# A change to a kernel

A Trainium2 kernel in Tile. Each change is traced through the code before it is run; then its result is given, and at the end why.

## The inputs

The reference program's inputs, by name, type and shape:

~~~text
x: float32 [2, 1024, 256]
cond_1024: float32 [2, 256]
L0_cond_Wx: float32 [256, 1024]
L0_cond_Wh: float32 [256, 1024]
L0_cond_b: float32 [1024]
L1_cond_W_router: float32 [8, 512]
L1_cond_router_bias: float32 [8]
L1_cond_s_w1: float32 [2, 512, 256]
L1_cond_s_w3: float32 [2, 512, 256]
L1_cond_s_w2: float32 [2, 256, 512]
L1_cond_r_w1: float32 [8, 256, 256]
L1_cond_r_w2: float32 [8, 256, 256]
~~~

## The kernel

This version passes the check below.

~~~python
from collections import deque
from contextlib import ExitStack
import concourse.bass as bass
import concourse.tile as tile
from concourse import mybir
from concourse.masks import make_identity
from concourse._compat import with_exitstack
F32 = mybir.dt.float32
BF16 = mybir.dt.bfloat16
AF = mybir.ActivationFunctionType
ALU = mybir.AluOpType
AX = mybir.AxisListType
PSUM = bass.MemoryType.PSUM
P = 128
N = 2
T = 1024
D = 256
K = D // P
Q = 4
ROWS = P // Q
TB = ROWS // N
E = 8
HR = 256
NS = 2
HS = 512
TOP_K = 2
GROUPS = [128] * 7 + [64] * 2
FILL_BANKS = 3
ROOM = 4
OUT_SCALE = 1.0 / (NS + TOP_K)
RSQRT2 = 0.7071067811865476
BLOCKS = [(0, 0, 0, 128), (0, 1, 0, 64), (1, 0, 0, 128), (0, 1, 64, 128), (1, 1, 0, 128)]
class Fill:
    def __init__(self):
        self.pe, self.act, self.dve = deque(), deque(), deque()
        self.step = 0
        self.banks = FILL_BANKS
    def add(self, queue, cost, fn, lag):
        queue.append((self.step + lag, cost, fn))
    def to_act(self, cost, fn, lag=0):
        self.add(self.act, cost, fn, lag)
    def to_dve(self, cost, fn, lag=1):
        self.add(self.dve, cost, fn, lag)
    def run(self, queue, budget):
        while queue and queue[0][0] <= self.step and queue[0][1] <= budget:
            _, cost, fn = queue.popleft()
            budget -= cost
            fn()
    def run_pe(self, count):
        done = 0
        while done < count and self.pe and self.pe[0][0] <= self.banks:
            opens, fn = self.pe.popleft()
            self.banks -= opens
            fn()
            done += 1
        return done
    def let_go(self):
        self.banks += 1
@with_exitstack
def lstm_moe_kernel(
    ctx: ExitStack,
    tc: tile.TileContext,
    xT: bass.AP,
    condT: bass.AP,
    wx: bass.AP,
    wh: bass.AP,
    b: bass.AP,
    wrT: bass.AP,
    rbias: bass.AP,
    s_w1T: bass.AP,
    s_w3T: bass.AP,
    s_w2T: bass.AP,
    r_w1T: bass.AP,
    r_w2T: bass.AP,
    out: bass.AP,
):
    nc = tc.nc
    const = ctx.enter_context(tc.tile_pool(name="const", bufs=1))
    wx_sb = const.tile([P, K, 4 * D], F32, name="wx_sb")
    wh_sb = const.tile([P, K, 4 * D], F32, name="wh_sb")
    cond_sb = const.tile([P, K, N], F32, name="cond_sb")
    xT_sb = const.tile([P, K, T, N], F32, name="xT_sb")
    b_sb = const.tile([P, 4 * D], F32, name="b_sb")
    one_sb = const.tile([P, ROWS], F32, name="one_sb")
    nc.vector.memset(b_sb, 0.0)
    nc.vector.memset(one_sb, 0.0)
    nc.vector.memset(one_sb[0:1, :], 1.0)
    xT_v = xT.rearrange("(k p) t n -> p k t n", p=P)
    nc.sync.dma_start(out=b_sb[0:1, :], in_=b)
    nc.sync.dma_start(out=cond_sb, in_=condT.rearrange("(k p) n -> p k n", p=P))
    for k in range(K):
        nc.sync.dma_start(out=wx_sb[:, k, :], in_=wx[k * P : (k + 1) * P, :])
        nc.scalar.dma_start(out=wh_sb[:, k, :], in_=wh[k * P : (k + 1) * P, :])
    for q in range(4):
        for k in range(K):
            cols = slice(q * T // 4, (q + 1) * T // 4)
            nc.sync.dma_start(out=xT_sb[:, k, cols, :], in_=xT_v[:, k, cols, :])
    wr_sb = const.tile([P, 2 * K, E], F32, name="wr_sb")
    rb_sb = const.tile([P, E], F32, name="rb_sb")
    w1_sb = const.tile([P, K, NS * HS], F32, name="w1_sb")
    w3_sb = const.tile([P, K, NS * HS], F32, name="w3_sb")
    w2_sb = const.tile([P, NS * HS // P, D], F32, name="w2_sb")
    r1_sb = const.tile([P, K, E * HR], F32, name="r1_sb")
    r2_sb = const.tile([P, E * HR // P, D], F32, name="r2_sb")
    nc.sync.dma_start(out=wr_sb, in_=wrT.rearrange("(k p) e -> p k e", p=P))
    nc.sync.dma_start(out=rb_sb, in_=rbias.to_broadcast([P, E]))
    nc.sync.dma_start(out=w1_sb, in_=s_w1T.rearrange("(k p) f -> p k f", p=P))
    nc.sync.dma_start(out=w3_sb, in_=s_w3T.rearrange("(k p) f -> p k f", p=P))
    nc.sync.dma_start(out=w2_sb, in_=s_w2T.rearrange("(c p) d -> p c d", p=P))
    nc.sync.dma_start(out=r1_sb, in_=r_w1T.rearrange("(k p) f -> p k f", p=P))
    nc.sync.dma_start(out=r2_sb, in_=r_w2T.rearrange("(c p) d -> p c d", p=P))
    SHARED = OUT_SCALE / NS
    ident = const.tile([P, P], F32, name="ident")
    make_identity(nc, ident)
    ident_s = const.tile([P, P], F32, name="ident_s")
    nc.vector.tensor_scalar(ident_s, ident, 1.0 / SHARED, None, ALU.mult)
    rev = const.tile([P, E], F32, name="rev")
    nc.gpsimd.iota(
        rev,
        pattern=[[-1, E]],
        base=E,
        channel_multiplier=0,
        allow_small_or_imprecise_dtypes=True,
    )
    x2T = const.tile([P, K, T, N], F32, name="x2T")
    gates_ps = ctx.enter_context(tc.tile_pool(name="gates_ps", bufs=2, space=PSUM))
    fill_ps = ctx.enter_context(tc.tile_pool(name="fill_ps", bufs=FILL_BANKS, space=PSUM))
    stepp = ctx.enter_context(tc.tile_pool(name="step", bufs=3))
    stepsp = ctx.enter_context(tc.tile_pool(name="steps", bufs=2))
    hidden = ctx.enter_context(tc.tile_pool(name="hidden", bufs=1))
    work = ctx.enter_context(tc.tile_pool(name="work", bufs=3))
    route = ctx.enter_context(tc.tile_pool(name="route", bufs=2))
    fill = Fill()
    busy_ps = ctx.enter_context(tc.tile_pool(name="busy_ps", bufs=1, space=PSUM))
    busy_w = const.tile([P, P], BF16, name="busy_w")
    busy_x = const.tile([P, 512], BF16, name="busy_x")
    nc.vector.memset(busy_w, 1.0)
    nc.vector.memset(busy_x, 1.0)
    busy = busy_ps.tile([P, 512], F32, name="busy")
    cond_lg = const.tile([P, E], F32, name="cond_lg")
    x2 = x2T.rearrange("p k t n -> p k (t n)")
    out_tn = out.rearrange("n t d -> t n d")
    def condition_scores():
        cond_b = const.tile([P, K, P // N, N], F32, name="cond_b")
        nc.vector.tensor_copy(
            cond_b, cond_sb.unsqueeze(2).to_broadcast([P, K, P // N, N])
        )
        lg = fill_ps.tile([P, 2, 256], F32, name="ps_f")[:, :, :E]
        for k in range(K):
            nc.tensor.matmul(
                lg[:, 0, :], cond_b[:, k].rearrange("p s n -> p (s n)"), wr_sb[:, K + k, :],
                start=(k == 0), stop=(k == K - 1),
            )
        nc.vector.tensor_copy(cond_lg, lg[:, 0, :])
    def experts(t0, S):
        W = N * S
        NT = W // P
        mov = [x2[:, k, N * t0 : N * t0 + W] for k in range(K)]
        st = {}
        def lhs(k, i):
            return toks(mov[k], i)
        def toks(a, i):
            return a[:, i * P : (i + 1) * P]
        def scores(i):
            if i == 0:
                st["lg"] = fill_ps.tile([P, 2, 256], F32, name="ps_f")[:, :, :E]
            for k in range(K):
                nc.tensor.matmul(
                    st["lg"][:, i, :], lhs(k, i), wr_sb[:, k, :],
                    start=(k == 0), stop=(k == K - 1),
                )
            if i == NT - 1:
                fill.to_dve(0.2, add_condition)
        def big(name):
            return route.tile([P, NT, E], F32, name=name)
        def small(name):
            return route.tile([P, NT], F32, name=name)
        def wide(a):
            return a.unsqueeze(2).to_broadcast([P, NT, E])
        def add_condition():
            st["z"] = big("z")
            nc.vector.tensor_add(
                st["z"], st["lg"][:, :NT, :], cond_lg.unsqueeze(1).to_broadcast([P, NT, E])
            )
            fill.let_go()
            fill.to_act(0.25, squash, lag=1)
        def squash():
            st["s"] = big("s")
            nc.scalar.activation(st["s"], st["z"], AF.Sigmoid)
            for fn in choose():
                fill.to_dve(0.18, fn)
        def choose():
            s = st["s"]
            rev_w = rev.unsqueeze(1).to_broadcast([P, NT, E])
            ops = []
            sel0 = big("sel")
            ops.append(lambda: nc.vector.tensor_tensor(
                sel0, s, rb_sb.unsqueeze(1).to_broadcast([P, NT, E]), ALU.add))
            sel = sel0
            hots = []
            for j in range(TOP_K):
                m, eq, pos = small(f"m{j}"), big(f"eq{j}"), big(f"pos{j}")
                first, hot = small(f"first{j}"), big(f"hot{j}")
                ops.append(lambda m=m, sel=sel: nc.vector.tensor_reduce(m, sel, AX.X, ALU.max))
                ops.append(lambda eq=eq, sel=sel, m=m: nc.vector.tensor_tensor(
                    eq, sel, wide(m), ALU.is_equal))
                ops.append(lambda pos=pos, eq=eq: nc.vector.tensor_tensor(pos, eq, rev_w, ALU.mult))
                ops.append(lambda first=first, pos=pos: nc.vector.tensor_reduce(
                    first, pos, AX.X, ALU.max))
                ops.append(lambda hot=hot, pos=pos, first=first: nc.vector.tensor_tensor(
                    hot, pos, wide(first), ALU.is_equal))
                hots.append(hot)
                if j + 1 < TOP_K:
                    left = big(f"left{j}")
                    ops.append(lambda left=left, hot=hot, sel=sel: nc.vector.scalar_tensor_tensor(
                        left, hot, -3.0e38, sel, ALU.mult, ALU.add))
                    sel = left
            hot, picked = big("hot"), big("picked")
            den, ok, den_e, rec = small("den"), small("ok"), small("den_e"), small("rec")
            rec_ok, even = small("rec_ok"), small("even")
            scaled, evened, gate = big("scaled"), big("evened"), big("gate")
            st["gate"] = gate
            g = OUT_SCALE / 2
            ops += [
                lambda: nc.vector.tensor_add(hot, hots[0], hots[1]),
                lambda: nc.vector.tensor_mul(picked, hot, s),
                lambda: nc.vector.tensor_reduce(den, picked, AX.X, ALU.add),
                lambda: nc.vector.tensor_scalar(ok, den, 1e-9, None, ALU.is_gt),
                lambda: nc.vector.tensor_scalar(den_e, den, 1e-9, None, ALU.add),
                lambda: nc.vector.reciprocal(rec, den_e),
                lambda: nc.vector.scalar_tensor_tensor(rec_ok, rec, g, ok, ALU.mult, ALU.mult),
                lambda: nc.vector.tensor_scalar(
                    even, ok, -g / TOP_K, g / TOP_K, ALU.mult, ALU.add),
                lambda: nc.vector.tensor_tensor(scaled, picked, wide(rec_ok), ALU.mult),
                lambda: nc.vector.tensor_tensor(evened, hot, wide(even), ALU.mult),
                lambda: nc.vector.tensor_add(gate, scaled, evened),
            ]
            return ops
        def up_product(ps, half, w, c, k):
            nc.tensor.matmul(
                ps[:, half, :W], w[:, k, c * P : (c + 1) * P], mov[k],
                start=(k == 0), stop=(k == K - 1), skip_group_check=True,
            )
        def shared_up(c, i):
            if i == 0:
                if c == 0:
                    st["h_s"] = hidden.tile([P, NS * HS // P, N * P], F32, name="h_s")
                st["up"] = fill_ps.tile([P, 2, 256], F32, name="ps_f")
            up_product(st["up"], i // K, w3_sb if i // K else w1_sb, c, i % K)
            if i == 2 * K - 1:
                ps = st["up"]
                fill.to_act(0.4, lambda: shared_act(c, ps))
        def shared_act(c, ps):
            sg = work.tile([P, N * P], F32, name="sg")
            nc.scalar.activation(sg[:, :W], ps[:, 0, :W], AF.Sigmoid)
            y = work.tile([P, N * P], F32, name="y")
            fill.to_dve(0.4, lambda: nc.vector.tensor_mul(y[:, :W], ps[:, 0, :W], sg[:, :W]))
            fill.to_dve(0.4, lambda: shared_gate(c, ps, y))
        def shared_gate(c, ps, y):
            nc.vector.tensor_mul(st["h_s"][:, c, :W], ps[:, 1, :W], y[:, :W])
            fill.let_go()
        def routed_up(c2, i):
            if i == 0:
                if c2 == 0:
                    st["h_r"] = hidden.tile([P, E * HR // P, N * P], F32, name="h_r")
                st["up"] = fill_ps.tile([P, 2, 256], F32, name="ps_f")
            up_product(st["up"], i // K, r1_sb, 2 * c2 + i // K, i % K)
            if i == 2 * K - 1:
                ps = st["up"]
                fill.to_act(0.65, lambda: routed_act(c2, ps))
        def routed_act(c2, ps):
            er = work.tile([P, 2, N * P], F32, name="er")
            nc.scalar.activation(er[:, :, :W], ps[:, :, :W], AF.Erf, scale=RSQRT2)
            for half in range(2):
                fill.to_dve(0.45, lambda half=half: routed_gate(c2, half, ps, er))
        def routed_gate(c2, half, ps, er):
            nc.vector.scalar_tensor_tensor(
                st["h_r"][:, 2 * c2 + half, :W], er[:, half, :W], 1.0, ps[:, half, :W],
                ALU.add, ALU.mult,
            )
            if half:
                fill.let_go()
        def shared_down(i, c):
            if c < 0:
                st["down"] = fill_ps.tile([P, 2, 256], F32, name="ps_f")
                x_kqj = st["down"][:, 0, :].rearrange("p (q k j) -> p k q j", q=Q, k=K)
                for k in range(K):
                    nc.tensor.matmul(
                        x_kqj[:, k], lhs(k, i), ident_s,
                        start=(k == 0), stop=False, skip_group_check=True,
                    )
                return
            last = c == NS * HS // P - 1
            nc.tensor.matmul(
                st["down"][:, 0, :], toks(st["h_s"][:, c, :], i), w2_sb[:, c, :],
                start=False, stop=last, skip_group_check=True,
            )
            if last:
                ps = st["down"]
                fill.to_dve(0.45, lambda: begin_sum(i, ps))
        def begin_sum(i, ps):
            st["acc", i] = work.tile([P, D], F32, name="acc")
            nc.vector.tensor_scalar(st["acc", i], ps[:, 0, :], SHARED, None, ALU.mult)
            fill.let_go()
        def routed_down(i, e2, j):
            if j == 0:
                st["down"] = fill_ps.tile([P, 2, 256], F32, name="ps_f")
            ps, half, h = st["down"], j // (HR // P), j % (HR // P)
            c = (2 * e2 + half) * (HR // P) + h
            nc.tensor.matmul(
                ps[:, half, :], toks(st["h_r"][:, c, :], i), r2_sb[:, c, :],
                start=(h == 0), stop=(h == HR // P - 1), skip_group_check=True,
            )
            if j == 2 * (HR // P) - 1:
                for half in range(2):
                    fill.to_dve(0.5, lambda half=half: add_expert(i, 2 * e2 + half, ps[:, half, :]))
        def add_expert(i, e, ps):
            acc = st["acc", i]
            nc.vector.scalar_tensor_tensor(
                acc, ps, st["gate"][:, i, e : e + 1], acc, ALU.mult, ALU.add
            )
            if e % 2:
                fill.let_go()
            if e == E - 1:
                t = t0 + i * (P // N)
                nc.sync.dma_start(out=out_tn[t : t + P // N], in_=acc)
        units = [(int(i == 0), lambda i=i: scores(i)) for i in range(NT)]
        for c in range(NS * HS // P):
            units += [(int(i == 0), lambda c=c, i=i: shared_up(c, i)) for i in range(2 * K)]
        for c2 in range(E * HR // P // 2):
            units += [(int(i == 0), lambda c2=c2, i=i: routed_up(c2, i)) for i in range(2 * K)]
        for i in range(NT):
            units += [
                (int(c < 0), lambda i=i, c=c: shared_down(i, c))
                for c in range(-1, NS * HS // P)
            ]
            for e2 in range(E // 2):
                units += [
                    (int(j == 0), lambda i=i, e2=e2, j=j: routed_down(i, e2, j))
                    for j in range(2 * (HR // P))
                ]
        fill.pe.extend(units)
    SLOT = K * ROWS
    DIAG = SLOT + N
    hs, diags = [], []
    for i in range(2):
        flat = const.tile([P, TB * DIAG], F32, name=f"h{i}")
        nc.gpsimd.memset(flat, 0.0)
        hs.append(flat[:, : TB * SLOT].rearrange("p (u k r) -> p u k r", k=K, r=ROWS))
        diags.append(flat.rearrange("p (u s) -> p u s", s=DIAG)[:, :, :SLOT])
    def h_at(t):
        return hs[t // TB % 2][:, t % TB]
    def h_cols(t):
        u = t % TB
        return h_at(t)[:, :, N * u : N * (u + 1)]
    def project(ps, grp, k):
        for m in range(K):
            for q in range(Q):
                cols = slice(q * D + m * P, q * D + (m + 1) * P)
                nc.tensor.matmul(
                    ps[m][q * ROWS : (q + 1) * ROWS],
                    one_sb if k < 0 else xT_sb[:, k, grp * TB : (grp + 1) * TB, :],
                    b_sb[:, cols] if k < 0 else wx_sb[:, k, cols],
                    start=(k < 0),
                    stop=False,
                    skip_group_check=True,
                )
    def gates_tile():
        tiles = [gates_ps.tile([P, 2, P], F32, name=f"ps{m}") for m in range(K)]
        return [[a[:, i] for a in tiles] for i in range(2)]
    def residual(grp, u0, u1):
        t0 = grp * TB - 1
        nc.gpsimd.tensor_add(
            x2T[:, :, t0 + u0 : t0 + u1, :],
            xT_sb[:, :, t0 + u0 : t0 + u1, :],
            diags[grp % 2][:, u0:u1].rearrange("p u (k r) -> p k u r", r=ROWS)[:, :, :, :N],
        )
    ends, e0 = {}, 0
    for S in GROUPS:
        ends[e0 + S - 1] = (e0, S)
        e0 += S
    assert e0 == T
    nc.vector.tensor_copy(h_cols(0), cond_sb)
    zero = const.tile([P, TB, K, N], F32, name="zero")
    nc.vector.memset(zero, 0.0)
    def results():
        flat = stepsp.tile([P, TB, K, 9 * N], F32, name="results")
        sgm = flat[:, :, :, : 6 * N].rearrange("p u m (a n z) -> p u m a n z", n=N, z=2)
        gf = flat[:, :, :, 6 * N : 8 * N].rearrange("p u m (n z) -> p u m n z", z=2)
        for m in range(K):
            nc.scalar.activation(sgm[:, :, m, 0, :, 0], zero[:, :, m], AF.Copy)
        return sgm, gf, flat[:, :, :, 8 * N :]
    nxt_results = results()
    c_prev = [stepp.tile([P, N, 2], F32, name=f"c{m}") for m in range(K)]
    for m in range(K):
        nc.vector.memset(c_prev[m], 0.0)
    nxt, nxt_turned = gates_tile()
    for k in range(-1, K):
        project(nxt, 0, k)
    condition_scores()
    due = 0
    for t in range(T):
        fill.step = t
        grp, u = divmod(t, TB)
        if u == 0:
            ps, turned = nxt, nxt_turned
            sgm, gf, tnh = nxt_results
        for k, m, c0, c1 in BLOCKS:
            for q in range(Q):
                nc.tensor.matmul(
                    ps[m][q * ROWS : (q + 1) * ROWS][:, c0:c1],
                    h_at(t)[:, k, :],
                    wh_sb[:, k, q * D + m * P + c0 : q * D + m * P + c1],
                    start=False,
                    stop=(u == TB - 1 and k == K - 1),
                    skip_group_check=True,
                )
        ahead = t + TB < T and u in (1, 6, 11)
        if ahead:
            if u == 1:
                nxt, nxt_turned = gates_tile()
            project(nxt, grp + 1, u // 5 - 1)
        left = max(1, due - t)
        done = fill.run_pe(-(-len(fill.pe) // left))
        for _ in range(ROOM - 2 * done - 2 * ahead):
            nc.tensor.matmul(busy, busy_w, busy_x, start=True, stop=True, skip_group_check=True)
        rows = slice(N * u, N * (u + 1))
        gT = [turned[m].rearrange("p (a r) -> p a r", r=ROWS) for m in range(K)]
        c_new = [stepp.tile([P, N, 2], F32, name=f"c{m}") for m in range(K)]
        seen = [stepp.tile([P, N], F32, name=f"seen{m}") for m in range(K)]
        def transpose(m):
            nc.vector.transpose(turned[m], ps[m])
        def squash(m):
            nc.scalar.activation(sgm[:, u, m, :, :, 1], gT[m][:, 0:3, rows], AF.Sigmoid)
            nc.scalar.activation(gf[:, u, m, :, 0], gT[m][:, 3, rows], AF.Tanh)
        def forget(m):
            nc.vector.tensor_mul(gf[:, u, m, :, 1], sgm[:, u, m, 1, :, 1], c_prev[m][:, :, 1])
        def cell(m):
            nc.vector.tensor_copy(seen[m], gf[:, u, m, :, 0])
            nc.vector.tensor_tensor_scan(
                c_new[m].rearrange("p n z -> p (n z)"),
                sgm[:, u, m, 0].rearrange("p n z -> p (n z)"),
                gf[:, u, m].rearrange("p n z -> p (n z)"),
                0.0, ALU.mult, ALU.add,
            )
        def squash_cell(m):
            nc.scalar.activation(tnh[:, u, m], c_new[m][:, :, 1], AF.Tanh)
        def output(m):
            nc.vector.tensor_mul(h_cols(t + 1)[:, m], sgm[:, u, m, 2, :, 1], tnh[:, u, m])
        for fn in (transpose, squash):
            for m in range(K):
                fn(m)
        for m in range(K):
            forget(m)
            cell(m)
            squash_cell(m)
        for m in range(K):
            output(m)
        if u == TB // 2 and t + TB < T:
            nxt_results = results()
        else:
            fill.run(fill.act, 1.0)
        c_prev = c_new
        if u == TB - 1:
            residual(grp, int(grp == 0 or t - TB in ends), TB)
        if t in ends:
            residual(grp + 1, 0, 1)
            if t == T - 1:
                drain(fill)
            t0, S = ends[t]
            experts(t0, S)
            due = t + S
        if u == TB // 2 and t > TB:
            met = stepp.tile([P, 1], F32, name="met")
            nc.vector.tensor_copy(met, x2T[:, 0, t - u - 2, :1])
        fill.run(fill.dve, 0.5)
    drain(fill)
def drain(fill):
    while fill.pe or fill.act or fill.dve:
        fill.step += 1
        fill.run_pe(4)
        fill.run(fill.act, 100.0)
        fill.run(fill.dve, 100.0)
def kernel(
    x,
    cond_1024,
    L0_cond_Wx,
    L0_cond_Wh,
    L0_cond_b,
    L1_cond_W_router,
    L1_cond_router_bias,
    L1_cond_s_w1,
    L1_cond_s_w3,
    L1_cond_s_w2,
    L1_cond_r_w1,
    L1_cond_r_w2,
):
    import numpy as np
    import concourse.bacc as bacc
    from concourse.bass_utils import run_bass_kernel_spmd
    def units(w):
        w = np.asarray(w)
        return w.reshape(Q, K, ROWS, -1).swapaxes(0, 1).reshape(w.shape)
    def gates(w):
        w = np.asarray(w)
        return w.reshape(-1, 4, Q, K, ROWS).transpose(0, 2, 3, 1, 4).reshape(w.shape)
    def up(w):
        return units(np.asarray(w).transpose(2, 0, 1).reshape(D, -1))
    def down(w):
        return np.asarray(w).transpose(0, 2, 1).reshape(-1, D)
    wr = np.asarray(L1_cond_W_router).T
    ins = {
        "xT": units(np.asarray(x).transpose(2, 1, 0)),
        "condT": units(np.asarray(cond_1024).T),
        "wx": gates(units(L0_cond_Wx)),
        "wh": gates(units(L0_cond_Wh)),
        "b": gates(np.asarray(L0_cond_b).reshape(1, -1)),
        "wrT": np.concatenate([units(wr[:D]), units(wr[D:])]),
        "rbias": np.asarray(L1_cond_router_bias).reshape(1, -1),
        "s_w1T": up(L1_cond_s_w1),
        "s_w3T": up(L1_cond_s_w3),
        "s_w2T": down(L1_cond_s_w2),
        "r_w1T": up(L1_cond_r_w1),
        "r_w2T": down(L1_cond_r_w2),
    }
    nc = bacc.Bacc("TRN2", target_bir_lowering=False, num_devices=1)
    arrays, args = {}, []
    for name, a in ins.items():
        a = np.ascontiguousarray(a)
        arrays[f"in_{name}_dram"] = a
        args.append(
            nc.dram_tensor(
                f"in_{name}_dram", a.shape, mybir.dt.from_np(a.dtype), kind="ExternalInput"
            ).ap()
        )
    args.append(nc.dram_tensor("out_dram", (N, T, D), F32, kind="ExternalOutput").ap())
    with tile.TileContext(nc) as tc:
        with tc.manual_schedule():
            lstm_moe_kernel(tc, *args)
    r = run_bass_kernel_spmd(nc, [arrays], core_ids=[0])
    return r.results[0]["out_dram"]
~~~

## The check

Each version is built for the chip and then run in the instruction-level simulator with its race detector on. The run must end, and the outputs must be finite and agree with the reference within bounds. A version can fail by a data race, a semaphore race, a deadlock, NaN or inf, wrong values, a read of memory that it has not written, or a refusal by the build. The simulator fills memory that was never written with NaN and refuses most reads of bytes that still belong to an earlier tile. Tile gives a tile its slot at its first write; tiles of one tag take their slots in the order in which the code first writes them, while other ready work may be reordered; a deadlock over slots is found when the kernel is built.

## Change 1, to the kernel above

~~~diff
--- before.py
+++ after.py
@@ -25,8 +25,8 @@
 HS = 512
 TOP_K = 2
 GROUPS = [128] * 7 + [64] * 2
-FILL_BANKS = 3
-ROOM = 4
+FILL_BANKS = 2
+ROOM = 2
 OUT_SCALE = 1.0 / (NS + TOP_K)
 RSQRT2 = 0.7071067811865476
 BLOCKS = [(0, 0, 0, 128), (0, 1, 0, 64), (1, 0, 0, 128), (0, 1, 64, 128), (1, 1, 0, 128)]
@@ -125,18 +125,15 @@
     x2T = const.tile([P, K, T, N], F32, name="x2T")
     gates_ps = ctx.enter_context(tc.tile_pool(name="gates_ps", bufs=2, space=PSUM))
     fill_ps = ctx.enter_context(tc.tile_pool(name="fill_ps", bufs=FILL_BANKS, space=PSUM))
+    cells_ps = ctx.enter_context(tc.tile_pool(name="cells_ps", bufs=1, space=PSUM))
     stepp = ctx.enter_context(tc.tile_pool(name="step", bufs=3))
     stepsp = ctx.enter_context(tc.tile_pool(name="steps", bufs=2))
     hidden = ctx.enter_context(tc.tile_pool(name="hidden", bufs=1))
     work = ctx.enter_context(tc.tile_pool(name="work", bufs=3))
     route = ctx.enter_context(tc.tile_pool(name="route", bufs=2))
     fill = Fill()
-    busy_ps = ctx.enter_context(tc.tile_pool(name="busy_ps", bufs=1, space=PSUM))
-    busy_w = const.tile([P, P], BF16, name="busy_w")
-    busy_x = const.tile([P, 512], BF16, name="busy_x")
-    nc.vector.memset(busy_w, 1.0)
-    nc.vector.memset(busy_x, 1.0)
-    busy = busy_ps.tile([P, 512], F32, name="busy")
+    busy_x = const.tile([P, 2 * P], F32, name="busy_x")
+    nc.vector.memset(busy_x, 0.0)
     cond_lg = const.tile([P, E], F32, name="cond_lg")
     x2 = x2T.rearrange("p k t n -> p k (t n)")
     out_tn = out.rearrange("n t d -> t n d")
@@ -366,8 +363,8 @@
                     skip_group_check=True,
                 )
     def gates_tile():
-        tiles = [gates_ps.tile([P, 2, P], F32, name=f"ps{m}") for m in range(K)]
-        return [[a[:, i] for a in tiles] for i in range(2)]
+        tiles = [gates_ps.tile([P, 4, P], F32, name=f"ps{m}") for m in range(K)]
+        return [a[:, 0] for a in tiles], [a[:, 1] for a in tiles], tiles[0][:, 2:]
     def residual(grp, u0, u1):
         t0 = grp * TB - 1
         nc.gpsimd.tensor_add(
@@ -391,10 +388,11 @@
             nc.scalar.activation(sgm[:, :, m, 0, :, 0], zero[:, :, m], AF.Copy)
         return sgm, gf, flat[:, :, :, 8 * N :]
     nxt_results = results()
-    c_prev = [stepp.tile([P, N, 2], F32, name=f"c{m}") for m in range(K)]
+    cells = [cells_ps.tile([P, 2, N, 2], F32, name=f"c{m}") for m in range(K)]
+    c_prev = [cells[m][:, 1] for m in range(K)]
     for m in range(K):
-        nc.vector.memset(c_prev[m], 0.0)
-    nxt, nxt_turned = gates_tile()
+        nc.vector.memset(cells[m], 0.0)
+    nxt, nxt_turned, _ = gates_tile()
     for k in range(-1, K):
         project(nxt, 0, k)
     condition_scores()
@@ -404,6 +402,7 @@
         grp, u = divmod(t, TB)
         if u == 0:
             ps, turned = nxt, nxt_turned
+            nxt, nxt_turned, busy = gates_tile()
             sgm, gf, tnh = nxt_results
         for k, m, c0, c1 in BLOCKS:
             for q in range(Q):
@@ -417,16 +416,17 @@
                 )
         ahead = t + TB < T and u in (1, 6, 11)
         if ahead:
-            if u == 1:
-                nxt, nxt_turned = gates_tile()
             project(nxt, grp + 1, u // 5 - 1)
         left = max(1, due - t)
         done = fill.run_pe(-(-len(fill.pe) // left))
-        for _ in range(ROOM - 2 * done - 2 * ahead):
-            nc.tensor.matmul(busy, busy_w, busy_x, start=True, stop=True, skip_group_check=True)
+        for _ in range(ROOM - done - ahead):
+            nc.tensor.matmul(
+                busy.rearrange("p a j -> p (a j)"), busy_x[:, :P], busy_x,
+                start=(u == 0), stop=False, skip_group_check=True,
+            )
         rows = slice(N * u, N * (u + 1))
         gT = [turned[m].rearrange("p (a r) -> p a r", r=ROWS) for m in range(K)]
-        c_new = [stepp.tile([P, N, 2], F32, name=f"c{m}") for m in range(K)]
+        c_new = [cells[m][:, t % 2] for m in range(K)]
         seen = [stepp.tile([P, N], F32, name=f"seen{m}") for m in range(K)]
         def transpose(m):
             nc.vector.transpose(turned[m], ps[m])
~~~

### Trace

1. Hunks, in order.
- `FILL_BANKS` 3→2, `ROOM` 4→2: `fill_ps` slots, `Fill.banks`, filler matmul count.
- New PSUM pool `cells_ps` (bufs=1); `busy_ps`, `busy_w` and `busy` removed; `busy_x` becomes fp32 `[P, 256]` zeros.
- `gates_tile`: tags `ps0`, `ps1` grow to `[P, 4, 128]`; the third return is `tiles[0][:, 2:]`.
- `cells[m]` `[P, 2, N, 2]` in PSUM, memset to 0; `c_prev = cells[m][:, 1]`.
- `gates_tile()` moves from `u == 1` (only when `ahead`) to every `u == 0`.
- Filler matmul writes `busy` in the next gates tile, `start=(u == 0)`, count `ROOM - done - ahead`.
- `c_new = cells[m][:, t % 2]`.

2. Does PSUM fit? A gates tile is 4×128×4 = 2048 B, one bank. `gates_ps`: 2 tags × 2 bufs = 4 banks. `fill_ps`: 2. `cells_ps`: `c0` and `c1`, 32 B each, a bank each = 2. The total is 8 × 2048 = 16384 B, exactly the 8 banks. The old total was 4+3+1 = 8. SBUF shrinks.

3. Are the new operands legal? Filler: stationary `busy_x[:, :P]` 128×128 fp32, moving 128×256, output columns 256..511 of one bank, contiguous under `"p a j -> p (a j)"`. The Trainium skill, page "PSUM — Partial Sum Buffer", states that VectorE writes to PSUM need 4-byte dtypes and that a VectorE instruction may take at most one PSUM tensor input. The memset and `tensor_tensor_scan` write fp32. `forget` has one PSUM input, `c_prev[m][:, :, 1]`; `sgm` is SBUF. The scan's inputs are both SBUF. `squash_cell` is a ScalarE read of PSUM. GpSimd and DMA touch no `cells` bytes.

4. Are cell values right, and written before read? t=0: `forget` reads half 1 (memset zero), the scan writes half 0. t=1: reads half 0, writes half 1. t=1023: reads half 0, writes half 1. `c_prev = c_new` keeps the parity. Can ScalarE and VectorE meet in the bank? `squash_cell(m)` of step t writes `tnh`, read by `output(m)`, which feeds the step t+1 matmuls, transpose, `squash` and then `forget`. That data chain puts the ScalarE read before the next VectorE access. `c0` and `c1` sit in separate banks.

5. Can the filler clear the written-bits of the next group's projection? That same page states that a start matmul clears the bits of its whole bank on the quadrants it writes, and that matmuls complete in program order. `start=True` occurs only at `u == 0`; `project(nxt, grp + 1, -1)` comes at `u == 1` with `start=(k < 0)` on all four quadrants of `ps0` and `ps1`. Fillers at u ≥ 1 have `start=False` and address only columns 256..511, while the gates use 0..127 and `turned` 128..255. The gate sums survive.

6. If no filler runs at `u == 0` (done ≥ 2) in groups 0..62, the first write is `project` at u=1, which clears the bank's bits. The next filler then overwrites columns 256..511 and adds to nothing stale. During group g only TensorE touches tile g+1; `transpose` and `squash` use tile g, another bank.

7. Slots of `ps0`: tile g+1 takes the slot of tile g−1 at t=16g. The last readers of tile g−1 are the `transpose`/`squash` of step 16g−1, emitted earlier and waiting on no filler into tile g+1. No cycle forms.

8. The last group, t=1008..1023, has no `project` (`t + TB < T` false). If done ≥ 2 at t=1008, the first filler has `start=False` on a slot whose bits at columns 256..511 were left set, and it would add onto an earlier tile's bytes. So `done` at t=1008 must be run out. Per step: PE, then ACT (budget 1.0, default lag 0; where `results()` runs, at u = 8, it takes the place of ACT), then DVE (budget 0.5, default lag 1).

9. `experts(768,128)` at t=895 queues 2+32+32+2×25 = 116 units, due=1023. The previous group ends its units about 4 steps early by the same count, so banks=2. t=896, 897: scores. t=898..905: shared 0 and 1. The 23 routing ops take t=900..911 at two a step; `shared_gate` 0 frees a bank at t=913. From t=914 one unit runs per step (106 ≤ 109). After t=959, 56 are done and 60 remain; routed 5 is half done, banks=1. `experts(896,64)` adds 1+64+25 = 90, making 150, due=1023.

10. The request is now 3 per step up to t=996 and 4 or 5 after that, limited by banks (done in brackets).
- 960 (3), 961 (3), 962 (0), 963 (3), 964 (1): routed 5..7 end.
- 965..967 (3 each): shared down of i=0.
- 968 (3), 969 (3), 970 (2), 971 (0), 972 (3), 973 (1), 974 (3), 975 (1): four expert pairs.
- 976..978: shared down of i=1. 979..986 repeat the pattern above; 90 remain.
- 987 (1) scores, 988 (0), 989 (3), 990 (3), 991 (2): shared 0 and 1 open both banks, 81 remain.
- Routing ops fill the DVE budget t=991..1002; `y` 0 at 1003; `shared_gate` 0 at 1004 gives banks=1.
- 1005 (4) shared 2, banks=0; 1006 (0), gate 1 frees one; 1007 (4) shared 3, banks=0, DVE runs only `y` 2.
- 1008: head unit opens a bank, banks=0, so done=0.

`ROOM - done - ahead` = 2: two fillers with `start=True` write columns 256..511 on all 128 partitions. Later `start=False` fillers add zero onto this tile's own zeros. The suspicion of step 8 closes on `start=(u == 0)`.

11. The last `gates_tile()` leaves its `ps1` tile never written and never read. It takes no slot; how the builder treats it is not in the printed lines.

12. Do two fill banks deadlock or reorder data? Each `let_go()` follows the last read of its tile (`shared_gate`, `routed_gate` half 1, `begin_sum`, odd `add_expert`, `add_condition`), and `run_pe` opens a tile only when `opens <= self.banks`. `condition_scores` finishes its copy before the loop. Readers of `h_r`: routed pair 7 is released at 966, before the expert units at 968. In the 90-unit group, expert pair 3 is the fifth opening after routed 7; with two banks and a FIFO DVE queue, both `routed_gate` halves are emitted first. `gate` ops precede `add_expert` in the same queue. The backlog at t=1023 is emptied by `drain(fill)` before `experts(960, 64)`.

13. Removed lines: the `busy_w` memset and the old `busy` bank ordered nothing that carries data. `busy_x` is memset before its first read, and its zero products reach no output.

14. No fault is certain. PSUM is full but fits, the cells alternate correctly, and the gate accumulation keeps its bits. The riskiest new access is the filler into the last group's tile, closed by `start=(u == 0)` together with done=0 at t=1008. That count is fixed at build time but turns on a one-step parity. The unused last `ps1` tile is a residual risk at build. The forecast is a pass.

Verdict before the run: it passes the check (chance of passing: 77 in 100).

### Result

The version passed the check. It also gave the right result on a Trainium2 chip.

## Why change 1 passed

A near version read memory that it had not written, or went out of bounds:

~~~text
RuntimeError: Attempt to read data for psum tensor ps0_1514 (id: 10) accessed memory that's potentially conflicting with
  - ps0_180 (line 366, id: 6)
~~~

From that version to this one:

~~~diff
--- before.py
+++ after.py
@@ -420,8 +420,8 @@
         left = max(1, due - t)
         done = fill.run_pe(-(-len(fill.pe) // left))
-        for _ in range(ROOM - done - ahead if t else 0):
+        for _ in range(ROOM - done - ahead):
             nc.tensor.matmul(
                 busy.rearrange("p a j -> p (a j)"), busy_x[:, :P], busy_x,
-                start=False, stop=False, skip_group_check=True,
+                start=(u == 0), stop=False, skip_group_check=True,
             )
         rows = slice(N * u, N * (u + 1))
~~~

The riskiest new access is the filler matmul into `busy`, columns 256..511 of the next `ps0` tile, whose slot held the tile of two groups earlier.

The rule is from the Trainium skill, page "PSUM — Partial Sum Buffer": a matmul without the start flag adds where the written-bit is set, and a start matmul clears the bank's bits. Fillers issued after `project`'s clear at `u == 1` leave those bits set for the slot's next tile. `start=(u == 0)` makes that tile's first filler clear and overwrite. Where `done` ≥ 2 at `u == 0`, `project` clears first. The last group has no `project`, but `done` is 0 at t=1008.

The near version has `start=False` on every filler and no filler at t=0. The first tile gets no filler after `project` clears its bank, so the bits met at t=16 are clear. At t=32 they are set, and the add touches an earlier tile's bytes. `ps0_1514` and `ps0_180` are likely the tiles of t=32 and t=0; the message names no step. It says "read" although that page gives TensorE no PSUM read; the accumulate is likely what is counted.

On a chip the near version would likely add zero onto zeros that reach no output (not run). The kernel before the change was protected by `start=True` on its own `busy` tile.

The trace in hindsight. Steps 8 and 10 decided it: step 8 named the add onto a reused slot's bytes, and step 10 closed it on `start=(u == 0)`. The counts hold on recount: 116, 90 and 150 units, 81 left after t=991, done=0 at t=1008.

The trace gave the flag this role only for the last group. It is needed at every boundary from t=32 where a filler precedes `project`, which is likely where the near version failed.

Step 11 rested on builder behaviour that is not printed. The result settles that the unwritten last `ps1` tile and all 8 banks in use are accepted.

To carry over. When a filler matmul moves from its own PSUM tile into spare columns of a rotating tile, find the first matmul into the bank at each reuse of the slot, the last group included. Give it the start flag if the earlier tile left the written-bits of those columns set.
